# A change to a kernel

A Trainium2 kernel in raw Bass. Each change is traced through the code before it is run; then its result is given, and at the end why.

## The inputs

From the reference program:

~~~python
kernel_name = 'mk_xattn_ffn_d1_seqx_r8_75fbd6'
~~~

The reference program's inputs, by name, type and shape:

~~~text
x: float32 [2, 512, 128]
ctx_1024: float32 [2, 154, 128]
L0_xattn_ln_m_g: float32 [128]
L0_xattn_ln_m_b: float32 [128]
L0_xattn_ln_l_g: float32 [128]
L0_xattn_ln_l_b: float32 [128]
L0_xattn_Wq: float32 [128, 1024]
L0_xattn_Wkv: float32 [128, 2048]
L0_xattn_Wout: float32 [1024, 128]
L0_ffn_Wg: float32 [128, 8]
L0_ffn_W1: float32 [8, 128, 256]
L0_ffn_b1: float32 [8, 256]
L0_ffn_W2: float32 [8, 256, 128]
L0_ffn_b2: float32 [8, 128]
~~~

## The kernel

This version passes the check below. Parts that the changes do not touch are left out, as marked.

~~~python
from contextlib import ExitStack
import concourse.bass as bass
from concourse import mybir
F32 = mybir.dt.float32
F32R = mybir.dt.float32r
ALU = mybir.AluOpType
ACT = mybir.ActivationFunctionType
AX = mybir.AxisListType
P = 128
B, N, D = 2, 512, 128
M = 154
H, HD = 16, 64
PAIRS = H // 2
STEPS = PAIRS * B
J = N + M
JP = J + 2
JH = J // 2
QT = N // P
KT = 6
KP = J // KT
TILES = 2 * QT
CT = 2
CP = M // CT
E, HID, TOPK = 8, 256, 2
HC = HID // P
EPS = 1e-5
SCALE = HD ** -0.5
TURN_A = {n: 2 * n - 3 for n in range(2, TILES)}
PVS = {n: n - 4 for n in range(4, TILES)}
PVS_LATE = {0: KT - 2, 1: KT - 1}
UNITS = {0: "Q", 2: "K0", 4: "K1", 6: "V0", 7: "V1"}
TURN_B = {n: 2 * n - 2 for n in range(1, TILES - 1)}
O_COPY = 2
SPLIT_V = 7
SPLIT_QK = 6
RING = 6
def unit_of(beat, last):
    kind = UNITS.get(beat)
    return None if last and kind and kind[0] in "QK" else kind
def xattn_moe(nc, x, ctx_in, g_m, b_m, g_l, b_l, wq, wkv, wout, wg, w1, b1, w2, b2, out):
    with ExitStack() as stack:
        def sb(name, shape, dt=F32):
            return stack.enter_context(nc.sbuf_tensor(name, shape, dt))
        def ps(name, shape):
            return stack.enter_context(nc.psum_tensor(name, shape, F32))
        def sem(name):
            return stack.enter_context(nc.semaphore(name))
        x_tok = sb("x_tok", [P, B, QT, D])
        ctx_tok = sb("ctx_tok", [CP, B, CT, D])
        rows = sb("rows", [E * HC + 4, P])
        cols = sb("cols", [P, E * HC + 4])
        ident = sb("ident", [P, P])
# ... lines 53 to 55 left out
        moments = sb("moments", [P, B, QT + CT, 2])
        var_eps = sb("var_eps", [P, B, QT + CT])
        rstd = sb("rstd", [P, B, QT + CT])
        normed = sb("normed", [P, B, QT + CT, D])
        kv_t = sb("kv_t", [P, B, JP])
        kv_hi = sb("kv_hi", [P, B, JP], F32R)
        kv_lo = sb("kv_lo", [P, B, JP], F32R)
        wqk_raw = sb("wqk_raw", [P, 2, P])
        wqk_hi = sb("wqk_hi", [P, 2, P], F32R)
        wqk_lo = sb("wqk_lo", [P, 2, P], F32R)
        wv_raw = sb("wv_raw", [P, P])
        wv_hi = sb("wv_hi", [P, P], F32R)
        wv_lo = sb("wv_lo", [P, P], F32R)
        q_st = sb("q_st", [P, B, 2, 2, N], F32R)
        k_pair = sb("k_pair", [P, 2, JP], F32R)
        k_st = sb("k_st", [P, B, 2, JP], F32R)
# ... lines 72 to 78 left out
        wout_sb = sb("wout_sb", [P, PAIRS, D])
        w1_sb = sb("w1_sb", [P, E, HID])
        w1_hi = sb("w1_hi", [P, E, HID], F32R)
        w1_lo = sb("w1_lo", [P, E, HID], F32R)
        w2_sb = sb("w2_sb", [P, E * HC, D])
        wg_sb = sb("wg_sb", [P, E])
        b2_sb = sb("b2_sb", [E, D])
# ... lines 86 to 100 left out
        slots = ps("slots", [P, 2, 2, N])
        turned = ps("turned", [P, 2, N])
        proj = ps("proj", [P, N])
        o_ps = ps("o_ps", [P, N])
        hid_ps = slots[:, :, :, :].rearrange("p a b n -> p (a b) n")
        x_in = [sem(f"x_in{b}") for b in range(B)]
        ctx_loaded = sem("ctx_loaded")
        rows_loaded = sem("rows_loaded")
        wqk_loaded = sem("wqk_loaded")
        wv_loaded = sem("wv_loaded")
        w1_loaded = sem("w1_loaded")
        tail_loaded = sem("tail_loaded")
        consts = sem("consts")
        cols_turned = sem("cols_turned")
        cols_ready = sem("cols_ready")
        setup_p = sem("setup_p")
        setup_v = sem("setup_v")
        var_ready = sem("var_ready")
        rstd_ready = sem("rstd_ready")
        normed_ready = sem("normed_ready")
        norm_turned = sem("norm_turned")
        kv_ready = sem("kv_ready")
        kv_hi_ready = sem("kv_hi_ready")
        kv_lo_ready = sem("kv_lo_ready")
        wqk_hi_ready = sem("wqk_hi_ready")
        wqk_split = sem("wqk_split")
        wv_hi_ready = sem("wv_hi_ready")
        wv_split = sem("wv_split")
# ... lines 129 to 135 left out
        prob_done = sem("prob_done")
        q_hi_done = sem("q_hi_done")
        q_lo_done = sem("q_lo_done")
        q_doubled = sem("q_doubled")
        k_hi_done = sem("k_hi_done")
        k_lo_done = sem("k_lo_done")
        k_stacked = sem("k_stacked")
        v_copied = sem("v_copied")
        turn_ready = sem("turn_ready")
        even_copied = sem("even_copied")
# ... lines 146 to 171 left out
        wq_pair = wq.rearrange("d (r c) -> d r c", c=P)
        wkv_pair = wkv.rearrange("d (r c) -> d r c", c=P)
        def in_step(run):
            def for_engine(eng):
                for b in range(B):
                    run(0, b, b, b, False)
                with eng.Fori(1, PAIRS - 1) as pair:
                    for b in range(B):
                        run(pair, b, 2 * pair + b, B, False)
                for b in range(B):
                    run(PAIRS - 1, b, 2 * (PAIRS - 1) + b, B, b == B - 1)
            return for_engine
        @block.sync
        def _(sp):
            for b in range(B):
                sp.dma_start(x_tok[:, b], x[b].rearrange("(t p) d -> p t d", p=P)).then_inc(x_in[b], 16)
                if b == 0:
                    sp.dma_start(ctx_tok[:, :, :, :].rearrange("p b t d -> p (b t) d"),
                                 ctx_in.rearrange("b (t p) d -> p (b t) d", p=CP)).then_inc(ctx_loaded, 16)
            sp.dma_start(wv_raw[:, :], wkv_pair[:, PAIRS]).then_inc(wv_loaded, 16)
            def load_qk(pair):
                sp.wait_ge(wqk_split, pair)
                sp.dma_start(wqk_raw[:, 0], wq_pair[:, bass.ds(pair, 1)]).then_inc(wqk_loaded, 16)
                sp.dma_start(wqk_raw[:, 1], wkv_pair[:, bass.ds(pair, 1)]).then_inc(wqk_loaded, 16)
            def load_v(pair):
                sp.wait_ge(wv_split, pair)
                sp.dma_start(wv_raw[:, :], wkv_pair[:, bass.ds(pair + PAIRS, 1)]).then_inc(wv_loaded, 16)
            def spread(b, step):
                sp.wait_ge(q_lo_done, 2 * (step + 1))
                for h in range(2):
                    own, other = slice(h * HD, (h + 1) * HD), slice((1 - h) * HD, (2 - h) * HD)
                    sp.dma_start(q_st[other, b, h].bitcast(F32), q_st[own, b, h].bitcast(F32)) \
                      .then_inc(q_doubled, 16)
                sp.wait_ge(k_lo_done, 2 * (step + 1))
                for h in range(2):
                    for part in range(2):
                        sp.dma_start(k_st[part * HD:(part + 1) * HD, b, h, :].bitcast(F32),
                                     k_pair[h * HD:(h + 1) * HD, part, :].bitcast(F32)).then_inc(k_stacked, 16)
            spread(0, 0)
            load_qk(1)
            spread(1, 1)
            load_v(1)
            with sp.Fori(1, PAIRS - 1) as pair:
                spread(0, 2 * pair)
                load_qk(pair + 1)
                spread(1, 2 * pair + 1)
                load_v(pair + 1)
            spread(0, STEPS - 2)
            spread(1, STEPS - 1)
            for b in range(B):
                sp.wait_ge(acc_v, QT * E * (b + 1))
                sp.dma_start(out[b].rearrange("(t p) d -> p t d", p=P), acc[:, b]).then_inc(stored, 16)
            sp.wait_ge(stored, 16 * B)
        @block.tensor
        def _(pe):
            def three(out_ap, st_hi, st_lo, mv_hi, mv_lo):
                pe.matmul(out_ap, st_hi, mv_hi, start=True, stop=False)
                pe.matmul(out_ap, st_hi, mv_lo, start=False, stop=False)
                return pe.matmul(out_ap, st_lo, mv_hi, start=False, stop=True)
            def scores(b, step, n, first):
                h, t, slot = n // QT, n % QT, n % 2
                if n < 2:
                    if first:
                        pe.wait_ge(exp_done, TILES * (step - 1) + n + 7)
                else:
                    pe.wait_ge(exp_done, TILES * step + n - 1)
                if n == 0:
                    pe.wait_ge(q_doubled, 32 * (step + 1))
                    pe.wait_ge(k_stacked, 64 * (step + 1))
                for part in range(2):
                    for half in range(2):
                        mm = pe.matmul(slots[:, slot, half, 0:JH + 1], q_st[:, b, h, part, t * P:(t + 1) * P],
                                       k_st[:, b, h, half * JH:half * JH + JH + 1],
                                       start=(part == 0), stop=(part == 1))
                mm.then_inc(scores_ready, 1)
            def project_q(b):
                three(proj[:, :], wqk_hi[:, 0, :], wqk_lo[:, 0, :], kv_hi[:, b, 0:N], kv_lo[:, b, 0:N]) \
                    .then_inc(q_ready, 1)
            def project_k(b, half):
                at = slice(half * JP // 2, (half + 1) * JP // 2)
                three(proj[:, 0:JP // 2], wqk_hi[:, 1, :], wqk_lo[:, 1, :], kv_hi[:, b, at], kv_lo[:, b, at]) \
                    .then_inc(k_ready, 1)
            def project_v(b, half):
                for k in range(KT // 2):
                    kt = half * KT // 2 + k
                    at = slice(kt * KP, (kt + 1) * KP)
                    mm = three(proj[0:KP, k * P:(k + 1) * P], kv_hi[:, b, at], kv_lo[:, b, at],
                               wv_hi[:, :], wv_lo[:, :])
                mm.then_inc(v_ready, 1)
            def project(pair, b, step, first, last, kind):
                if kind == "Q":
                    if first == 0 and b == 0:
                        pe.wait_ge(k_lo_done, 2)
                        pe.wait_ge(kv_lo_ready, 2)
                    else:
                        pe.wait_ge(v_copied, 2 * step)
                    pe.wait_ge(wqk_split, pair + b + 1)
                    project_q(1 - b)
                elif kind == "K0":
                    pe.wait_ge(q_lo_done, 2 * (step + 2))
                    project_k(1 - b, 0)
                elif kind == "K1":
                    pe.wait_ge(k_lo_done, 2 * (step + 2) - 1)
                    project_k(1 - b, 1)
                elif kind == "V0":
                    if last:
                        pe.wait_ge(v_copied, 2 * step)
                    else:
                        pe.wait_ge(k_lo_done, 2 * (step + 2))
                    pe.wait_ge(wv_split, pair + 1)
                    project_v(b, 0)
                else:
                    pe.wait_ge(v_copied, 2 * step + 1)
                    project_v(b, 1)
            def turn(b, of, i, no_earlier=False):
                kt, h = i // 2, i % 2
                if i < 2:
                    pe.wait_ge(prob_done, TILES * of + QT * (h + 1))
                g = i - 2
                if g >= 0 or not no_earlier:
                    pe.wait_ge(even_copied if g % 2 == 0 else odd_copied, 6 * of + g // 2 + 1)
                for t in range(QT):
                    mm = pe.transpose(turned[0:KP, i % 2, t * P:(t + 1) * P],
                                      probs[:, b, h * QT + t, kt * KP:(kt + 1) * KP], ident[:, :])
                mm.then_inc(turn_ready, 1)
            def pv(b, of, kt, no_earlier=False):
                if kt == 0:
                    pe.wait_ge(v_copied, 2 * (of + 1))
# ... lines 300 to 303 left out
                for h in range(2):
                    mm = pe.matmul(o_ps[h * HD:(h + 1) * HD, :], v_sb[0:KP, b, kt, h * HD:(h + 1) * HD],
                                   ring[0:KP, (2 * kt + h) % RING, :], start=(kt == 0), stop=(kt == KT - 1))
                mm.then_inc(pv_done, 1)
            pe.wait_ge(consts, 1)
            pe.wait_ge(rows_loaded, 16 * 5)
            pe.transpose(o_ps[:, 0:E * HC + 4], rows[:, :], ident[0:E * HC + 4, 0:E * HC + 4]) \
              .then_inc(cols_turned, 1)
            for b in range(B):
                pe.wait_ge(normed_ready, (QT + CT) * (b + 1))
                if b == 1:
                    pe.wait_ge(kv_ready, 3)
                for t in range(QT):
                    pe.transpose(turned[:, 0, t * P:(t + 1) * P], normed[:, b, t, :], ident[:, :])
                for t in range(CT):
                    mm = pe.transpose(turned[:, 1, t * CP:(t + 1) * CP], normed[0:CP, b, QT + t, :],
                                      ident[0:CP, 0:CP])
                mm.then_inc(norm_turned, 1)
                if b == 0:
                    pe.wait_ge(kv_lo_ready, 1)
                    pe.wait_ge(wqk_split, 1)
                    project_q(0)
                    pe.wait_ge(q_lo_done, 2)
                    project_k(0, 0)
                    pe.wait_ge(k_lo_done, 1)
                    project_k(0, 1)
            pe.wait_ge(kv_ready, 5)
            def run(pair, b, step, first, last):
                for n in range(TILES):
                    scores(b, step, n, first)
                    if first >= 1 and n in TURN_A:
                        turn(1 - b, step - 1, TURN_A[n], no_earlier=(first == 1))
                    if n in PVS_LATE and first >= 2:
                        pv(b, step - 2, PVS_LATE[n])
                    if first >= 1 and n in PVS:
                        pv(1 - b, step - 1, PVS[n], no_earlier=(first == 1))
                    if unit_of(n, last):
                        project(pair, b, step, first, last, unit_of(n, last))
                    if first >= 1 and n in TURN_B:
                        turn(1 - b, step - 1, TURN_B[n], no_earlier=(first == 1))
            in_step(run)(pe)
            def out_project(b, bank):
                for t in range(QT):
                    for r in range(PAIRS):
                        mm = pe.matmul(bank[:, t * P:(t + 1) * P], o_t[:, b, r, t * P:(t + 1) * P],
                                       wout_sb[:, r, :], start=(r == 0), stop=(r == PAIRS - 1))
                mm.then_inc(out_proj, 1)
            def turn_x2(b):
                pe.wait_ge(normed_ready, B * (QT + CT) + QT * (b + 1))
                if b:
                    pe.wait_ge(acc_ready, 1)
                for t in range(QT):
                    mm = pe.transpose(proj[:, t * P:(t + 1) * P], normed[:, b, t, :], ident[:, :])
                mm.then_inc(x2_turned, 1)
            def logits(b):
                pe.wait_ge(x2_copied, b + 1)
                pe.wait_ge(o_copied, STEPS) if b == 0 else pe.wait_ge(score_copied, 1)
                for t in range(QT):
                    mm = pe.matmul(o_ps[:, t * E:(t + 1) * E], kv_t[:, b, t * P:(t + 1) * P], wg_sb[:, :],
                                   start=True, stop=True)
                mm.then_inc(logits_ready, 1)
            def bias_term(b):
                pe.wait_ge(score_ready, b + 1)
                for t in range(QT):
                    mm = pe.transpose(o_ps[0:E, t * P:(t + 1) * P], score[:, b, t, :], ident[:, :])
                mm.then_inc(score_turned, 1)
                pe.wait_ge(score_copied, b + 1)
                pe.wait_ge(x2_lo, b + 1)
                for t in range(QT):
                    mm = pe.matmul(proj[:, t * P:(t + 1) * P], score_t[:, b, t * P:(t + 1) * P],
                                   b2_sb[:, :], start=True, stop=True)
                mm.then_inc(bias_ready, 1)
            def hidden(g):
                b, e = g // E, g % E
# ... lines 378 to 388 left out
            def expert_out(g):
                e = g % E
                if g >= 2:
                    pe.wait_ge(acc_v, QT * (g - 1))
                elif g == 0:
                    pe.wait_ge(odd_copied, 6 * STEPS)
                pe.wait_ge(relu_done, HC * (g + 1))
                for t in range(QT):
                    for c in range(HC):
                        mm = pe.matmul(turned[:, g % 2, t * P:(t + 1) * P],
                                       ring[:, (g * HC + c) % RING, t * P:(t + 1) * P],
                                       w2_sb[:, e * HC + c, :], start=(c == 0), stop=(c == HC - 1))
                mm.then_inc(y_ready, 1)
# ... lines 402 to 426 left out
            expert_out(B * E - 1)
        @block.scalar
        def _(act):
            act.dma_start(rows[0:E * HC, :], b1.rearrange("e (c p) -> (e c) p", p=P)).then_inc(rows_loaded, 16)
            for n, v in enumerate([g_l, b_l, g_m, b_m]):
                act.dma_start(rows[E * HC + n:E * HC + n + 1, :], v.rearrange("(a d) -> a d", a=1)) \
                   .then_inc(rows_loaded, 16)
            act.dma_start(wqk_raw[:, 0], wq_pair[:, 0]).then_inc(wqk_loaded, 16)
            act.dma_start(wqk_raw[:, 1], wkv_pair[:, 0]).then_inc(wqk_loaded, 16)
            act.dma_start(w1_sb[:, :, :], w1.rearrange("e d h -> d e h")).then_inc(w1_loaded, 16)
            act.dma_start(wout_sb[:, :, :], wout.rearrange("(r p) d -> p r d", p=P)).then_inc(tail_loaded, 16)
            act.dma_start(w2_sb[:, :, :], w2.rearrange("e (c p) d -> p (e c) d", p=P)).then_inc(tail_loaded, 16)
            act.dma_start(wg_sb[:, :], wg).then_inc(tail_loaded, 16)
            act.dma_start(b2_sb[:, :], b2).then_inc(tail_loaded, 16)
            def split_qk(n):
                act.wait_ge(wqk_loaded, 32 * (n + 1))
                act.copy(wqk_hi[:, :, :], wqk_raw[:, :, :]).then_inc(wqk_hi_ready, 1)
            def split_v(n):
                act.wait_ge(wv_loaded, 16 * (n + 1))
                act.copy(wv_hi[:, :], wv_raw[:, :]).then_inc(wv_hi_ready, 1)
            def q_high(b, step):
                act.wait_ge(q_ready, step + 1)
                for h in range(2):
                    own = slice(h * HD, (h + 1) * HD)
                    act.activation(q_st[own, b, h, 0, :], proj[own, :], ACT.Copy, scale=SCALE) \
                       .then_inc(q_hi_done, 1)
            def k_high(step, half, none_before=False):
                act.wait_ge(k_ready, 2 * step + half + 1)
                if half == 0 and not none_before:
                    act.wait_ge(k_stacked, 64 * step)
                at = slice(half * JP // 2, (half + 1) * JP // 2)
                act.copy(k_pair[:, 0, at], proj[:, 0:JP // 2]).then_inc(k_hi_done, 1)
            def copy_v(b, step, half):
                act.wait_ge(v_ready, 2 * step + half + 1)
                kts = slice(half * KT // 2, (half + 1) * KT // 2)
                act.copy(v_sb[0:KP, b, kts].rearrange("p k c -> p (k c)"), proj[0:KP, 0:KT // 2 * P]) \
                   .then_inc(v_copied, 1)
            def copy_turned(of, i, no_earlier):
                act.wait_ge(turn_ready, 2 * KT * of + i + 1)
                if not (no_earlier and i < RING):
                    act.wait_ge(pv_done, KT * of + (i - RING) // 2 + 1)
                act.copy(ring[0:KP, i % RING, :], turned[0:KP, i % 2, :]).then_inc(even_copied, 1)
            act.wait_ge(cols_turned, 1)
            act.copy(cols[:, :], o_ps[:, 0:E * HC + 4]).then_inc(cols_ready, 1)
            split_qk(0)
            split_v(0)
            act.wait_ge(kv_ready, 3)
            act.copy(kv_hi[:, 0, :], kv_t[:, 0, :]).then_inc(kv_hi_ready, 1)
            q_high(0, 0)
            k_high(0, 0, none_before=True)
            k_high(0, 1)
            act.wait_ge(kv_ready, 5)
            act.copy(kv_hi[:, 1, :], kv_t[:, 1, :]).then_inc(kv_hi_ready, 1)
            def run(pair, b, step, first, last):
                for n in range(TILES):
                    kind = unit_of(n, last)
                    act.wait_ge(max_done, TILES * step + n + 1)
                    act.activation(probs[:, b, n, :].rearrange("p (a n) -> p a n", a=2),
                                   slots[:, n % 2, :, 0:JH], ACT.Exp, bias=neg_max[:, b, n:n + 1],
                                   accum_out=sums[:, b, n:n + 1]).then_inc(exp_done, 1)
                    if kind == "Q":
                        q_high(1 - b, step + 1)
                    elif kind and kind[0] == "K":
                        k_high(step + 1, int(kind[1]))
                    elif kind:
                        copy_v(b, step, int(kind[1]))
                    if first >= 1 and n in TURN_B:
                        copy_turned(step - 1, TURN_B[n], first == 1)
                    if b == 1 and n == SPLIT_V and not last:
                        act.wait_ge(v_ready, 2 * (step + 1))
                        split_v(pair + 1)
                    if b == 0 and n == SPLIT_QK and not (first == B and isinstance(pair, int)):
                        act.wait_ge(k_ready, 2 * (step + 2))
                        split_qk(pair + 1)
# ... lines 501 to 503 left out
            def gate_exp_of(b):
                act.wait_ge(gate_sub, b + 1)
                act.activation(g_exp[:, b], g_sub[:, b], ACT.Exp).then_inc(gate_exp, 1)
            def copy_x2(b):
                act.wait_ge(x2_turned, b + 1)
                act.copy(kv_t[:, b, 0:N], proj[:, :]).then_inc(x2_copied, 1)
                act.copy(kv_hi[:, b, 0:N], proj[:, :]).then_inc(x2_hi, 1)
            def relu(n):
                act.wait_ge(hid_ready, n + 1)
                if n >= RING:
                    act.wait_ge(y_ready, (n - RING) // HC + 1)
                act.activation(ring[:, n % RING, :], hid_ps[:, n % 4, :], ACT.Relu,
                               bias=cols[:, n % (E * HC):n % (E * HC) + 1]).then_inc(relu_done, 1)
            def copy_scores(b):
                act.wait_ge(score_turned, b + 1)
                act.copy(score_t[:, b, :], o_ps[0:E, :]).then_inc(score_copied, 1)
# ... lines 520 to 532 left out
        def _(dve):
            own = [0]
            def chained(op):
                op.then_inc(setup_v, 1)
                own[0] += 1
                dve.wait_ge(setup_v, own[0])
            def moments_of(b, tiles):
                for n, tile in tiles:
                    ins = dve.bn_stats(stats[0:tile.shape[0], b, n, :], tile)
                chained(ins)
                for n, tile in tiles:
                    ins = dve.bn_aggr(moments[0:tile.shape[0], b, n, :], stats[0:tile.shape[0], b, n, :])
                chained(ins)
            def apply_norm(b, tiles):
                for n, tile in tiles:
                    r = tile.shape[0]
                    dve.tensor_scalar(normed[0:r, b, n, :], tile, moments[0:r, b, n, 0:1],
                                      rstd[0:r, b, n:n + 1], ALU.subtract, ALU.mult).then_inc(normed_ready, 1)
            def q_low(b, step):
                for h in range(2):
                    own = slice(h * HD, (h + 1) * HD)
                    dve.wait_ge(q_hi_done, 2 * step + h + 1)
                    dve.scalar_tensor_tensor(q_st[own, b, h, 1, :], proj[own, :], SCALE,
                                             q_st[own, b, h, 0, :].bitcast(F32), ALU.mult, ALU.subtract) \
                       .then_inc(q_lo_done, 1)
            def k_low(step, half, none_before=False):
                dve.wait_ge(k_hi_done, 2 * step + half + 1)
                if half == 0 and not none_before:
                    dve.wait_ge(k_stacked, 64 * step)
                at = slice(half * JP // 2, (half + 1) * JP // 2)
                dve.tensor_tensor(k_pair[:, 1, at], proj[:, 0:JP // 2], k_pair[:, 0, at].bitcast(F32),
                                  ALU.subtract).then_inc(k_lo_done, 1)
            chained(dve.memset(moments[:, :, :, :], 1.0))
            dve.memset(kv_t[:, :, J:JP], 0.0).then_inc(kv_ready, 1)
            for b in range(B):
                if b == 0:
                    pass
                dve.wait_ge(x_in[b], 16)
                dve.wait_ge(ctx_loaded, 16)
                tiles = [(t, x_tok[:, b, t, :]) for t in range(QT)] + \
                        [(QT + t, ctx_tok[:, b, t, :]) for t in range(CT)]
                moments_of(b, tiles)
                dve.tensor_scalar(var_eps[:, b, 0:QT], moments[:, b, 0:QT, 1], 1.0 + EPS, EPS * EPS,
                                  ALU.mult, ALU.add).then_inc(var_ready, 1)
                dve.tensor_scalar(var_eps[:, b, QT:QT + CT], moments[:, b, QT:QT + CT, 1], EPS, None,
                                  ALU.add).then_inc(var_ready, 1)
                if b == 0:
                    dve.wait_ge(wqk_hi_ready, 1)
                    dve.tensor_tensor(wqk_lo[:, :, :], wqk_raw[:, :, :], wqk_hi[:, :, :].bitcast(F32),
                                      ALU.subtract).then_inc(wqk_split, 1)
                    dve.wait_ge(wv_hi_ready, 1)
                    dve.tensor_tensor(wv_lo[:, :], wv_raw[:, :], wv_hi[:, :].bitcast(F32),
                                      ALU.subtract).then_inc(wv_split, 1)
                dve.wait_ge(rstd_ready, b + 1)
                apply_norm(b, tiles)
                dve.wait_ge(norm_turned, b + 1)
                if b == 0:
                    dve.wait_ge(cols_ready, 1)
                g = E * HC
                dve.tensor_scalar(kv_t[:, b, 0:N], turned[:, 0, :], cols[:, g:g + 1], cols[:, g + 1:g + 2],
                                  ALU.mult, ALU.add).then_inc(kv_ready, 1)
                dve.tensor_scalar(kv_t[:, b, N:J], turned[:, 1, 0:M], cols[:, g + 2:g + 3],
                                  cols[:, g + 3:g + 4], ALU.mult, ALU.add).then_inc(kv_ready, 1)
                dve.wait_ge(kv_hi_ready, b + 1)
                dve.tensor_tensor(kv_lo[:, b, :], kv_t[:, b, :], kv_hi[:, b, :].bitcast(F32), ALU.subtract) \
                   .then_inc(kv_lo_ready, 1)
                if b == 0:
                    q_low(0, 0)
                    k_low(0, 0, none_before=True)
                    k_low(0, 1)
            def copy_turned(of, i, no_earlier):
                dve.wait_ge(turn_ready, 2 * KT * of + i + 1)
                if not (no_earlier and i < RING):
                    dve.wait_ge(pv_done, KT * of + (i - RING) // 2 + 1)
                dve.tensor_copy(ring[0:KP, i % RING, :], turned[0:KP, i % 2, :]).then_inc(odd_copied, 1)
            def reciprocal(b, step, n):
                dve.wait_ge(exp_done, TILES * step + n + 1)
                dve.reciprocal(recips[:, b, n:n + 1], sums[:, b, n:n + 1]).then_inc(recip_done, 1)
            def copy_output(b, of, pair):
                dve.wait_ge(pv_done, KT * (of + 1))
                if isinstance(pair, int):
                    to = o_t[:, b, pair, :]
                else:
                    to = o_t[:, b, bass.ds(pair, 1), :].rearrange("p a n -> p (a n)")
                dve.tensor_copy(to, o_ps[:, :]).then_inc(o_copied, 1)
            def run(pair, b, step, first, last):
                for n in range(TILES):
                    kind = unit_of(n, last)
                    dve.wait_ge(scores_ready, TILES * step + n + 1)
                    dve.tensor_reduce(neg_max[:, b, n:n + 1], slots[:, n % 2, :, 0:JH], AX.XY, ALU.max,
                                      negate=True).then_inc(max_done, 1)
                    if first >= 1 and n in TURN_A:
                        copy_turned(step - 1, TURN_A[n], first == 1)
                    if n >= 1:
                        reciprocal(b, step, n - 1)
                    elif first >= 1:
                        reciprocal(1 - b, step - 1, TILES - 1)
                    before = unit_of(n - 1, last)
                    if before == "Q":
                        q_low(1 - b, step + 1)
                    elif before and before[0] == "K":
                        k_low(step + 1, int(before[1]))
                    if n == O_COPY and first >= 2:
                        copy_output(b, step - 2, pair - 1)
                    if b == 1 and n == SPLIT_V and not last:
                        dve.wait_ge(wv_hi_ready, pair + 2)
                        dve.tensor_tensor(wv_lo[:, :], wv_raw[:, :], wv_hi[:, :].bitcast(F32),
                                          ALU.subtract).then_inc(wv_split, 1)
                    if b == 0 and n == SPLIT_QK and not (first == B and isinstance(pair, int)):
                        dve.wait_ge(wqk_hi_ready, pair + 2)
                        dve.tensor_tensor(wqk_lo[:, :, :], wqk_raw[:, :, :], wqk_hi[:, :, :].bitcast(F32),
                                          ALU.subtract).then_inc(wqk_split, 1)
            in_step(run)(dve)
            reciprocal(1, STEPS - 1, TILES - 1)
            copy_output(0, STEPS - 2, PAIRS - 1)
            def x1_and_moments(b, bank):
                dve.wait_ge(out_proj, b + 1)
                dve.tensor_tensor(acc[:, b].rearrange("p t d -> p (t d)"), bank,
                                  x_tok[:, b].rearrange("p t d -> p (t d)"), ALU.add).then_inc(x1_ready, 1)
                dve.wait_ge(x1_ready, b + 1)
                moments_of(b, [(t, acc[:, b, t, :]) for t in range(QT)])
                dve.tensor_scalar(var_eps[:, b, 0:QT], moments[:, b, 0:QT, 1], EPS, None, ALU.add) \
                   .then_inc(var_ready, 1)
            def norm_x1(b):
                dve.wait_ge(rstd_ready, B + b + 1)
                apply_norm(b, [(t, acc[:, b, t, :]) for t in range(QT)])
            def split_x2(b):
                dve.wait_ge(x2_hi, b + 1)
                dve.tensor_tensor(kv_lo[:, b, 0:N], proj[:, :], kv_hi[:, b, 0:N].bitcast(F32),
                                  ALU.subtract).then_inc(x2_lo, 1)
            def gate_start(b):
                dve.wait_ge(logits_ready, b + 1)
                lg = o_ps[:, 0:QT * E].rearrange("p (t e) -> p t e", e=E)
                chained(dve.tensor_reduce(g_neg[:, b, :], lg, AX.X, ALU.max))
                dve.tensor_tensor(g_sub[:, b], lg, g_neg[:, b, :].unsqueeze(2).to_broadcast([P, QT, E]),
                                  ALU.subtract).then_inc(gate_sub, 1)
# ... lines 669 to 691 left out
            def add_bias(b):
                dve.wait_ge(bias_ready, b + 1)
                dve.tensor_tensor(acc[:, b].rearrange("p t d -> p (t d)"), proj[:, :],
                                  acc[:, b].rearrange("p t d -> p (t d)"), ALU.add).then_inc(acc_ready, 1)
                dve.wait_ge(acc_ready, b + 1)
# ... lines 697 to 727 left out
        def _(pool):
            ones = pool.memset(ident[:, :], 0.0)
            ones.then_inc(setup_p, 1)
            pool.memset(earlier[:, :, :], 1.0).then_inc(setup_p, 1)
            pool.memset(half_power[:, :], -0.5).then_inc(setup_p, 1)
            pool.wait_ge(setup_p, 3)
            pool.affine_select(out=ident[:, :], in_=ident[:, :], compare_op=ALU.not_equal, fill=1.0,
                               base=0, pattern=[[-1, P]], channel_multiplier=1).then_inc(consts, 1)
            pool.affine_select(out=earlier[:, :, :], in_=earlier[:, :, :], compare_op=ALU.is_ge, fill=0.0,
                               base=-1, pattern=[[1, E], [-1, E]], channel_multiplier=0).then_inc(consts, 1)
            for b in range(B):
                pool.wait_ge(var_ready, 2 * (b + 1))
                pool.tensor_tensor(rstd[:, b, :], var_eps[:, b, :], half_power[:, :], ALU.pow) \
                    .then_inc(rstd_ready, 1)
            def run(pair, b, step, first, last):
                for n in range(TILES):
                    pool.wait_ge(recip_done, TILES * step + n + 1)
                    pool.tensor_tensor(probs[:, b, n, :], probs[:, b, n, :],
                                       recips[:, b, n:n + 1].to_broadcast([P, J]), ALU.mult) \
                        .then_inc(prob_done, 1)
            in_step(run)(pool)
            def split_w1(e):
                pool.tensor_copy(w1_hi[:, e, :], w1_sb[:, e, :]).then_inc(w1_hi_ready, 1)
                pool.wait_ge(w1_hi_ready, e + 1)
                pool.tensor_tensor(w1_lo[:, e, :], w1_sb[:, e, :], w1_hi[:, e, :].bitcast(F32), ALU.subtract) \
                    .then_inc(w1_split, 1)
            def scale_of(b):
                pool.wait_ge(var_ready, 2 * B + b + 1)
                pool.tensor_tensor(rstd[:, b, 0:QT], var_eps[:, b, 0:QT], half_power[:, 0:QT], ALU.pow) \
                    .then_inc(rstd_ready, 1)
            pool.wait_ge(w1_loaded, 16)
            for e in range(5):
                split_w1(e)
            scale_of(0)
            for e in range(5, E):
                split_w1(e)
            scale_of(1)
_INS = ['x', 'ctx_1024', 'L0_xattn_ln_m_g', 'L0_xattn_ln_m_b', 'L0_xattn_ln_l_g', 'L0_xattn_ln_l_b',
        'L0_xattn_Wq', 'L0_xattn_Wkv', 'L0_xattn_Wout', 'L0_ffn_Wg', 'L0_ffn_W1', 'L0_ffn_b1',
        'L0_ffn_W2', 'L0_ffn_b2']
def kernel(**inputs):
# ... lines 769 to 774 left out
    for name in _INS:
        a = _np.ascontiguousarray(inputs[name])
        arrays[f"in_{name}"] = a
        args.append(nc.dram_tensor(f"in_{name}", a.shape, _mybir.dt.from_np(a.dtype), kind="ExternalInput").ap())
    out = nc.dram_tensor("out_0", (B, N, D), _mybir.dt.float32, kind="ExternalOutput").ap()
# ... lines 780 to 783 left out
~~~

## The check

Each version is built for the chip and then run in the instruction-level simulator with its race detector on. The run must end, and the outputs must be finite and agree with the reference within bounds. A version can fail by a data race, a semaphore race, a deadlock, NaN or inf, wrong values, a read of memory that it has not written, or a refusal by the build. The simulator fills memory that was never written with NaN and refuses most reads of bytes that still belong to an earlier tile.

## Change 1, to the kernel above

~~~diff
--- before.py
+++ after.py
@@ -102,6 +102,7 @@
         turned = ps("turned", [P, 2, N])
         proj = ps("proj", [P, N])
         o_ps = ps("o_ps", [P, N])
+        first_k = [slots[:, 0, half, :] for half in range(2)]
         hid_ps = slots[:, :, :, :].rearrange("p a b n -> p (a b) n")
         x_in = [sem(f"x_in{b}") for b in range(B)]
         ctx_loaded = sem("ctx_loaded")
@@ -118,6 +119,7 @@
         var_ready = sem("var_ready")
         rstd_ready = sem("rstd_ready")
         normed_ready = sem("normed_ready")
+        normed1_ready = sem("normed1_ready")
         norm_turned = sem("norm_turned")
         kv_ready = sem("kv_ready")
         kv_hi_ready = sem("kv_hi_ready")
@@ -136,10 +138,9 @@
         prob_done = sem("prob_done")
         q_hi_done = sem("q_hi_done")
         q_lo_done = sem("q_lo_done")
-        q_doubled = sem("q_doubled")
+        spread_done = [sem(f"spread_done{h}") for h in range(2)]
         k_hi_done = sem("k_hi_done")
         k_lo_done = sem("k_lo_done")
-        k_stacked = sem("k_stacked")
         v_copied = sem("v_copied")
         turn_ready = sem("turn_ready")
         even_copied = sem("even_copied")
@@ -188,6 +189,7 @@
                 if b == 0:
                     sp.dma_start(ctx_tok[:, :, :, :].rearrange("p b t d -> p (b t) d"),
                                  ctx_in.rearrange("b (t p) d -> p (b t) d", p=CP)).then_inc(ctx_loaded, 16)
+            sp.dma_start(rows[0:E * HC, :], b1.rearrange("e (c p) -> (e c) p", p=P)).then_inc(rows_loaded, 16)
             sp.dma_start(wv_raw[:, :], wkv_pair[:, PAIRS]).then_inc(wv_loaded, 16)
             def load_qk(pair):
                 sp.wait_ge(wqk_split, pair)
@@ -196,19 +198,30 @@
             def load_v(pair):
                 sp.wait_ge(wv_split, pair)
                 sp.dma_start(wv_raw[:, :], wkv_pair[:, bass.ds(pair + PAIRS, 1)]).then_inc(wv_loaded, 16)
+            def double_q(b, h, step):
+                sp.wait_ge(q_lo_done, 2 * step + h + 1)
+                own, other = slice(h * HD, (h + 1) * HD), slice((1 - h) * HD, (2 - h) * HD)
+                sp.dma_start(q_st[other, b, h].bitcast(F32), q_st[own, b, h].bitcast(F32)) \
+                  .then_inc(spread_done[h], 16)
+            def stack_k(b, h, step):
+                sp.wait_ge(k_lo_done, 2 * (step + 1))
+                for part in range(2):
+                    sp.dma_start(k_st[part * HD:(part + 1) * HD, b, h, :].bitcast(F32),
+                                 k_pair[h * HD:(h + 1) * HD, part, :].bitcast(F32)).then_inc(spread_done[h], 16)
             def spread(b, step):
-                sp.wait_ge(q_lo_done, 2 * (step + 1))
                 for h in range(2):
-                    own, other = slice(h * HD, (h + 1) * HD), slice((1 - h) * HD, (2 - h) * HD)
-                    sp.dma_start(q_st[other, b, h].bitcast(F32), q_st[own, b, h].bitcast(F32)) \
-                      .then_inc(q_doubled, 16)
-                sp.wait_ge(k_lo_done, 2 * (step + 1))
+                    double_q(b, h, step)
                 for h in range(2):
-                    for part in range(2):
-                        sp.dma_start(k_st[part * HD:(part + 1) * HD, b, h, :].bitcast(F32),
-                                     k_pair[h * HD:(h + 1) * HD, part, :].bitcast(F32)).then_inc(k_stacked, 16)
-            spread(0, 0)
+                    stack_k(b, h, step)
+            for h in range(2):
+                stack_k(0, h, 0)
+                double_q(0, h, 0)
             load_qk(1)
+            sp.dma_start(w1_sb[:, :, :], w1.rearrange("e d h -> d e h")).then_inc(w1_loaded, 16)
+            sp.dma_start(wout_sb[:, :, :], wout.rearrange("(r p) d -> p r d", p=P)).then_inc(tail_loaded, 16)
+            sp.dma_start(w2_sb[:, :, :], w2.rearrange("e (c p) d -> p (e c) d", p=P)).then_inc(tail_loaded, 16)
+            sp.dma_start(wg_sb[:, :], wg).then_inc(tail_loaded, 16)
+            sp.dma_start(b2_sb[:, :], b2).then_inc(tail_loaded, 16)
             spread(1, 1)
             load_v(1)
             with sp.Fori(1, PAIRS - 1) as pair:
@@ -235,9 +248,10 @@
                         pe.wait_ge(exp_done, TILES * (step - 1) + n + 7)
                 else:
                     pe.wait_ge(exp_done, TILES * step + n - 1)
-                if n == 0:
-                    pe.wait_ge(q_doubled, 32 * (step + 1))
-                    pe.wait_ge(k_stacked, 64 * (step + 1))
+                if n == 1 and not first:
+                    pe.wait_ge(kv_lo_ready, 2 * B)
+                if t == 0:
+                    pe.wait_ge(spread_done[h], 48 * (step + 1))
                 for part in range(2):
                     for half in range(2):
                         mm = pe.matmul(slots[:, slot, half, 0:JH + 1], q_st[:, b, h, part, t * P:(t + 1) * P],
@@ -247,9 +261,9 @@
             def project_q(b):
                 three(proj[:, :], wqk_hi[:, 0, :], wqk_lo[:, 0, :], kv_hi[:, b, 0:N], kv_lo[:, b, 0:N]) \
                     .then_inc(q_ready, 1)
-            def project_k(b, half):
+            def project_k(b, half, bank=proj):
                 at = slice(half * JP // 2, (half + 1) * JP // 2)
-                three(proj[:, 0:JP // 2], wqk_hi[:, 1, :], wqk_lo[:, 1, :], kv_hi[:, b, at], kv_lo[:, b, at]) \
+                three(bank[:, 0:JP // 2], wqk_hi[:, 1, :], wqk_lo[:, 1, :], kv_hi[:, b, at], kv_lo[:, b, at]) \
                     .then_inc(k_ready, 1)
             def project_v(b, half):
                 for k in range(KT // 2):
@@ -261,8 +275,8 @@
             def project(pair, b, step, first, last, kind):
                 if kind == "Q":
                     if first == 0 and b == 0:
-                        pe.wait_ge(k_lo_done, 2)
-                        pe.wait_ge(kv_lo_ready, 2)
+                        pe.wait_ge(kv_lo_ready, 2 * B)
+                        pe.wait_ge(q_lo_done, 2)
                     else:
                         pe.wait_ge(v_copied, 2 * step)
                     pe.wait_ge(wqk_split, pair + b + 1)
@@ -309,25 +323,23 @@
             pe.wait_ge(rows_loaded, 16 * 5)
             pe.transpose(o_ps[:, 0:E * HC + 4], rows[:, :], ident[0:E * HC + 4, 0:E * HC + 4]) \
               .then_inc(cols_turned, 1)
-            for b in range(B):
-                pe.wait_ge(normed_ready, (QT + CT) * (b + 1))
-                if b == 1:
-                    pe.wait_ge(kv_ready, 3)
-                for t in range(QT):
-                    pe.transpose(turned[:, 0, t * P:(t + 1) * P], normed[:, b, t, :], ident[:, :])
+            def turn_inputs(b, bank):
+                for t in range(QT):
+                    pe.transpose(bank[:, 0, t * P:(t + 1) * P], normed[:, b, t, :], ident[:, :])
                 for t in range(CT):
-                    mm = pe.transpose(turned[:, 1, t * CP:(t + 1) * CP], normed[0:CP, b, QT + t, :],
+                    mm = pe.transpose(bank[:, 1, t * CP:(t + 1) * CP], normed[0:CP, b, QT + t, :],
                                       ident[0:CP, 0:CP])
                 mm.then_inc(norm_turned, 1)
-                if b == 0:
-                    pe.wait_ge(kv_lo_ready, 1)
-                    pe.wait_ge(wqk_split, 1)
-                    project_q(0)
-                    pe.wait_ge(q_lo_done, 2)
-                    project_k(0, 0)
-                    pe.wait_ge(k_lo_done, 1)
-                    project_k(0, 1)
-            pe.wait_ge(kv_ready, 5)
+            pe.wait_ge(normed_ready, QT + CT)
+            turn_inputs(0, turned)
+            pe.wait_ge(kv_lo_ready, 1)
+            pe.wait_ge(wqk_split, 1)
+            project_k(0, 0, first_k[0])
+            pe.wait_ge(kv_lo_ready, 2)
+            project_k(0, 1, first_k[1])
+            project_q(0)
+            pe.wait_ge(normed1_ready, QT + CT)
+            turn_inputs(1, slots[:, 1])
             def run(pair, b, step, first, last):
                 for n in range(TILES):
                     scores(b, step, n, first)
@@ -349,7 +361,7 @@
                                        wout_sb[:, r, :], start=(r == 0), stop=(r == PAIRS - 1))
                 mm.then_inc(out_proj, 1)
             def turn_x2(b):
-                pe.wait_ge(normed_ready, B * (QT + CT) + QT * (b + 1))
+                pe.wait_ge(normed_ready, QT + CT + QT * (b + 1))
                 if b:
                     pe.wait_ge(acc_ready, 1)
                 for t in range(QT):
@@ -427,17 +439,11 @@
             expert_out(B * E - 1)
         @block.scalar
         def _(act):
-            act.dma_start(rows[0:E * HC, :], b1.rearrange("e (c p) -> (e c) p", p=P)).then_inc(rows_loaded, 16)
+            act.dma_start(wqk_raw[:, 1], wkv_pair[:, 0]).then_inc(wqk_loaded, 16)
+            act.dma_start(wqk_raw[:, 0], wq_pair[:, 0]).then_inc(wqk_loaded, 16)
             for n, v in enumerate([g_l, b_l, g_m, b_m]):
                 act.dma_start(rows[E * HC + n:E * HC + n + 1, :], v.rearrange("(a d) -> a d", a=1)) \
                    .then_inc(rows_loaded, 16)
-            act.dma_start(wqk_raw[:, 0], wq_pair[:, 0]).then_inc(wqk_loaded, 16)
-            act.dma_start(wqk_raw[:, 1], wkv_pair[:, 0]).then_inc(wqk_loaded, 16)
-            act.dma_start(w1_sb[:, :, :], w1.rearrange("e d h -> d e h")).then_inc(w1_loaded, 16)
-            act.dma_start(wout_sb[:, :, :], wout.rearrange("(r p) d -> p r d", p=P)).then_inc(tail_loaded, 16)
-            act.dma_start(w2_sb[:, :, :], w2.rearrange("e (c p) d -> p (e c) d", p=P)).then_inc(tail_loaded, 16)
-            act.dma_start(wg_sb[:, :], wg).then_inc(tail_loaded, 16)
-            act.dma_start(b2_sb[:, :], b2).then_inc(tail_loaded, 16)
             def split_qk(n):
                 act.wait_ge(wqk_loaded, 32 * (n + 1))
                 act.copy(wqk_hi[:, :, :], wqk_raw[:, :, :]).then_inc(wqk_hi_ready, 1)
@@ -450,12 +456,13 @@
                     own = slice(h * HD, (h + 1) * HD)
                     act.activation(q_st[own, b, h, 0, :], proj[own, :], ACT.Copy, scale=SCALE) \
                        .then_inc(q_hi_done, 1)
-            def k_high(step, half, none_before=False):
+            def k_high(step, half, none_before=False, bank=proj):
                 act.wait_ge(k_ready, 2 * step + half + 1)
                 if half == 0 and not none_before:
-                    act.wait_ge(k_stacked, 64 * step)
+                    for h in range(2):
+                        act.wait_ge(spread_done[h], 48 * step)
                 at = slice(half * JP // 2, (half + 1) * JP // 2)
-                act.copy(k_pair[:, 0, at], proj[:, 0:JP // 2]).then_inc(k_hi_done, 1)
+                act.copy(k_pair[:, 0, at], bank[:, 0:JP // 2]).then_inc(k_hi_done, 1)
             def copy_v(b, step, half):
                 act.wait_ge(v_ready, 2 * step + half + 1)
                 kts = slice(half * KT // 2, (half + 1) * KT // 2)
@@ -470,13 +477,15 @@
             act.copy(cols[:, :], o_ps[:, 0:E * HC + 4]).then_inc(cols_ready, 1)
             split_qk(0)
             split_v(0)
-            act.wait_ge(kv_ready, 3)
-            act.copy(kv_hi[:, 0, :], kv_t[:, 0, :]).then_inc(kv_hi_ready, 1)
+            def inputs_high(b):
+                for i, at in enumerate([slice(0, N), slice(N, JP)]):
+                    act.wait_ge(kv_ready, 2 * b + i + 2)
+                    act.copy(kv_hi[:, b, at], kv_t[:, b, at]).then_inc(kv_hi_ready, 1)
+            inputs_high(0)
+            k_high(0, 0, none_before=True, bank=first_k[0])
+            k_high(0, 1, bank=first_k[1])
             q_high(0, 0)
-            k_high(0, 0, none_before=True)
-            k_high(0, 1)
-            act.wait_ge(kv_ready, 5)
-            act.copy(kv_hi[:, 1, :], kv_t[:, 1, :]).then_inc(kv_hi_ready, 1)
+            inputs_high(1)
             def run(pair, b, step, first, last):
                 for n in range(TILES):
                     kind = unit_of(n, last)
@@ -555,51 +564,52 @@
                     dve.scalar_tensor_tensor(q_st[own, b, h, 1, :], proj[own, :], SCALE,
                                              q_st[own, b, h, 0, :].bitcast(F32), ALU.mult, ALU.subtract) \
                        .then_inc(q_lo_done, 1)
-            def k_low(step, half, none_before=False):
+            def k_low(step, half, none_before=False, bank=proj):
                 dve.wait_ge(k_hi_done, 2 * step + half + 1)
                 if half == 0 and not none_before:
-                    dve.wait_ge(k_stacked, 64 * step)
+                    for h in range(2):
+                        dve.wait_ge(spread_done[h], 48 * step)
                 at = slice(half * JP // 2, (half + 1) * JP // 2)
-                dve.tensor_tensor(k_pair[:, 1, at], proj[:, 0:JP // 2], k_pair[:, 0, at].bitcast(F32),
+                dve.tensor_tensor(k_pair[:, 1, at], bank[:, 0:JP // 2], k_pair[:, 0, at].bitcast(F32),
                                   ALU.subtract).then_inc(k_lo_done, 1)
             chained(dve.memset(moments[:, :, :, :], 1.0))
             dve.memset(kv_t[:, :, J:JP], 0.0).then_inc(kv_ready, 1)
+            def input_tiles(b):
+                return [(t, x_tok[:, b, t, :]) for t in range(QT)] + \
+                       [(QT + t, ctx_tok[:, b, t, :]) for t in range(CT)]
             for b in range(B):
-                if b == 0:
-                    pass
                 dve.wait_ge(x_in[b], 16)
                 dve.wait_ge(ctx_loaded, 16)
-                tiles = [(t, x_tok[:, b, t, :]) for t in range(QT)] + \
-                        [(QT + t, ctx_tok[:, b, t, :]) for t in range(CT)]
-                moments_of(b, tiles)
+                moments_of(b, input_tiles(b))
                 dve.tensor_scalar(var_eps[:, b, 0:QT], moments[:, b, 0:QT, 1], 1.0 + EPS, EPS * EPS,
                                   ALU.mult, ALU.add).then_inc(var_ready, 1)
                 dve.tensor_scalar(var_eps[:, b, QT:QT + CT], moments[:, b, QT:QT + CT, 1], EPS, None,
                                   ALU.add).then_inc(var_ready, 1)
-                if b == 0:
-                    dve.wait_ge(wqk_hi_ready, 1)
-                    dve.tensor_tensor(wqk_lo[:, :, :], wqk_raw[:, :, :], wqk_hi[:, :, :].bitcast(F32),
-                                      ALU.subtract).then_inc(wqk_split, 1)
-                    dve.wait_ge(wv_hi_ready, 1)
-                    dve.tensor_tensor(wv_lo[:, :], wv_raw[:, :], wv_hi[:, :].bitcast(F32),
-                                      ALU.subtract).then_inc(wv_split, 1)
-                dve.wait_ge(rstd_ready, b + 1)
-                apply_norm(b, tiles)
+            dve.wait_ge(rstd_ready, 1)
+            apply_norm(0, input_tiles(0))
+            dve.wait_ge(wqk_hi_ready, 1)
+            dve.tensor_tensor(wqk_lo[:, :, :], wqk_raw[:, :, :], wqk_hi[:, :, :].bitcast(F32),
+                              ALU.subtract).then_inc(wqk_split, 1)
+            dve.wait_ge(wv_hi_ready, 1)
+            dve.tensor_tensor(wv_lo[:, :], wv_raw[:, :], wv_hi[:, :].bitcast(F32),
+                              ALU.subtract).then_inc(wv_split, 1)
+            def inputs_low(b, bank):
                 dve.wait_ge(norm_turned, b + 1)
-                if b == 0:
-                    dve.wait_ge(cols_ready, 1)
                 g = E * HC
-                dve.tensor_scalar(kv_t[:, b, 0:N], turned[:, 0, :], cols[:, g:g + 1], cols[:, g + 1:g + 2],
+                dve.tensor_scalar(kv_t[:, b, 0:N], bank[:, 0, :], cols[:, g:g + 1], cols[:, g + 1:g + 2],
                                   ALU.mult, ALU.add).then_inc(kv_ready, 1)
-                dve.tensor_scalar(kv_t[:, b, N:J], turned[:, 1, 0:M], cols[:, g + 2:g + 3],
+                dve.tensor_scalar(kv_t[:, b, N:J], bank[:, 1, 0:M], cols[:, g + 2:g + 3],
                                   cols[:, g + 3:g + 4], ALU.mult, ALU.add).then_inc(kv_ready, 1)
-                dve.wait_ge(kv_hi_ready, b + 1)
-                dve.tensor_tensor(kv_lo[:, b, :], kv_t[:, b, :], kv_hi[:, b, :].bitcast(F32), ALU.subtract) \
-                   .then_inc(kv_lo_ready, 1)
-                if b == 0:
-                    q_low(0, 0)
-                    k_low(0, 0, none_before=True)
-                    k_low(0, 1)
+                for i, at in enumerate([slice(0, N), slice(N, JP)]):
+                    dve.wait_ge(kv_hi_ready, 2 * b + i + 1)
+                    dve.tensor_tensor(kv_lo[:, b, at], kv_t[:, b, at], kv_hi[:, b, at].bitcast(F32),
+                                      ALU.subtract).then_inc(kv_lo_ready, 1)
+            dve.wait_ge(cols_ready, 1)
+            inputs_low(0, turned)
+            k_low(0, 0, none_before=True, bank=first_k[0])
+            k_low(0, 1, bank=first_k[1])
+            q_low(0, 0)
+            inputs_low(1, slots[:, 1])
             def copy_turned(of, i, no_earlier):
                 dve.wait_ge(turn_ready, 2 * KT * of + i + 1)
                 if not (no_earlier and i < RING):
@@ -739,6 +749,12 @@
                 pool.wait_ge(var_ready, 2 * (b + 1))
                 pool.tensor_tensor(rstd[:, b, :], var_eps[:, b, :], half_power[:, :], ALU.pow) \
                     .then_inc(rstd_ready, 1)
+            pool.wait_ge(rstd_ready, B)
+            for n in range(QT + CT):
+                tile = x_tok[:, 1, n, :] if n < QT else ctx_tok[:, 1, n - QT, :]
+                r = tile.shape[0]
+                pool.tensor_scalar(normed[0:r, 1, n, :], tile, moments[0:r, 1, n, 0:1],
+                                   rstd[0:r, 1, n:n + 1], ALU.subtract, ALU.mult).then_inc(normed1_ready, 1)
             def run(pair, b, step, first, last):
                 for n in range(TILES):
                     pool.wait_ge(recip_done, TILES * step + n + 1)
~~~

### Trace

1. The hunks, in order.
   - `first_k`: names for banks `slots[:, 0, 0]` and `slots[:, 0, 1]`.
   - Semaphores: `normed1_ready` is added. `q_doubled` and `k_stacked` become `spread_done[0]` and `spread_done[1]`.
   - SP: the `b1` rows load moves here. `double_q` and `stack_k` replace the body of `spread`. Step 0 is issued K first. The weight loads follow `load_qk(1)`.
   - PE `scores`: a `kv_lo_ready` wait at n=1 of step 0, and a `spread_done[h]` wait at t=0, which is n=0 and n=4.
   - PE projections: `project_k` takes a bank, and the first Q waits on `kv_lo_ready` 4 and `q_lo_done` 2.
   - PE prologue: K goes before Q, and batch 1 is turned into `slots[:, 1]`. `turn_x2` waits on a lower count.
   - ACT: loads reordered, `kv_hi` copied in two parts, K before Q.
   - DVE: statistics of both batches come first, `kv_lo` is made in two parts, and banks become parameters.
   - Pool: normalizes batch 1.

2. Do the moved loads still meet their counts? `rows_loaded` gets 16 from SP and 64 from ACT. PE waits for `16 * 5`, which needs every one, so mixing is harmless. `wqk_loaded` gets two increments and `split_qk(0)` waits for 32. The next pair of loads sits behind `wqk_split` 1, which DVE raises after ACT has made `wqk_hi`. Both hold. `tail_loaded` keeps its four increments and `w1_loaded` its one.

3. Does Pool read finished bytes for batch 1? DVE raises `var_ready` to 4 only after `bn_aggr` was chained through `setup_v`, and after `x_in[1]` and `ctx_loaded`. Pool waits `var_ready` 4, writes `rstd[:, 1]`, then waits `pool.wait_ge(rstd_ready, B)`. All operands are in SBUF, so the rule against Pool touching PSUM is kept. PE waits `normed1_ready` 6 before turning. In the tail, DVE's `normed_ready` stands at 6 and gains 4 per batch, so `QT + CT + QT * (b + 1)` gives 10 and 14. These close.

4. The input split. `kv_ready` counts 1 for the memset, then 2 and 3 for batch 0, 4 and 5 for batch 1. `inputs_high(b)` waits `2 * b + i + 2`, giving 2, 3, 4, 5. DVE waits `kv_hi_ready` 1 to 4 and raises `kv_lo_ready` 1 to 4. `project_k(0, 0)` reads columns 0:334 after `kv_lo_ready` 1, which covers 0:512. `project_k(0, 1)` reads 334:668 after 2, which covers all. Padding columns 666:668 come from the memset. This is sound.

5. Can the borrowed score banks collide? Bank `slots[:, 0, 0]` is written by PE, then read by ACT after `k_ready` 1, then by DVE after `k_hi_done` 1. Bank `slots[:, 0, 1]` follows the same chain with count 2. `scores` at n=0 overwrites them after `spread_done[0]` reaches 48. At step 0 that needs both `stack_k(0, 0, 0)` copies, which were issued after `k_lo_done` 2, provided no later increment fills the count. The only step 1 sources need PE's Q projection, which comes after this wait. It closes.

6. Banks `slots[:, 1]` hold batch 1's turned inputs. `scores` at n=1, step 0, has `if n == 1 and not first` and waits `kv_lo_ready` 4, which follows DVE's reads of both banks. `in_step` passes `first = 0` only at step 0, so that is the only trip needing it. The removed `kv_ready` 5 wait also guarded `turned`; PE's wait for `kv_lo_ready` 4 comes before any later `turn`. Closed.

7. Can the prologue hang? PE gives K0, K1, then Q. ACT consumes K0, K1, then Q, and DVE does the same. The K results are in separate banks, so no projection waits for a predecessor. SP needs `k_lo_done` 2, then `q_lo_done` 1 and 2, which match DVE's order. PE's second turn needs only Pool. DVE's `inputs_low(1, ...)` comes before its run loop, as does ACT's `inputs_high(1)`. No cycle is found.

8. Now the merged semaphore. Per step and per h, `double_q` adds 16 and `stack_k` adds 32, so 48 is the right total. The question is whether an increment of step 1 can reach `spread_done[1]` before step 0's have all arrived. Previously PE waited on both totals at n=0, before it issued the next step's Q projection. Now `if t == 0: pe.wait_ge(spread_done[h], 48 * (step + 1))` waits on h=0 at n=0 and on h=1 only at n=4.

9. First trip by hand. SP issues `stack_k(0, 0, 0)`, `double_q(0, 0, 0)`, `stack_k(0, 1, 0)` and `double_q(0, 1, 0)`. The last two functions give three DMAs, each adding 16 to `spread_done[1]`. PE passes n=0 on `spread_done[0]` 48 alone. Unit "Q" is at beat 0, so PE then waits `kv_lo_ready` 4, `q_lo_done` 2 and `wqk_split` 1, and runs `project_q(1)`. ACT does `q_high(1, 1)` after exp 0. DVE does `q_low(1, 1)` in beat 1, raising `q_lo_done` to 3 and 4.

10. SP meanwhile passed `load_qk(1)` on `wqk_split` 1 and issued the weight loads, none of which waits. In `spread(1, 1)` it meets `q_lo_done` 4 and issues `double_q(1, 1, 1)`, another 16 on `spread_done[1]`. Nothing on this path has waited for `spread_done[1]` to reach 48. The waits for 48 on h=1 are in ACT and DVE at K0 (beats 2 and 3) and in PE at n=4. All come after the Q work that releases this DMA.

11. Does one queue order them? All are SP DMAs. The Trainium skill's DMA page says completion is not FIFO per issuing engine. It also says that two DMAs in flight sharing one semaphore can let a wait pass before the earlier has landed. So the count can hold, say, 32 plus part of step 0's third copy plus part of step 1's Q copy. The wait for 48 is then met by different increments.

12. Does a middle trip repair it? At step s, `double_q(1 - b, 1, s + 1)` again needs only PE past n=0, and so only `spread_done[0]`. `load_qk` and `load_v` wait for weight splits of the same or earlier beats, not for the h=1 total. The hole recurs. On the last step no next Q exists, so only there is it absent. For h=0 every next increment does follow PE's wait at n=0.

13. Consequence: PE could read `k_st[:, b, 1]` or `q_st[:, b, 1]` before the copies land, and ACT or DVE could overwrite `k_pair` under a copy. Usual timing hides this, since several beats pass. The values would likely be right, but the ordering is not established.

14. Weighing. The borrowed banks, two-part inputs and Pool normalization hold. The one fault found is the shared count `spread_done[1]`, first at step 0, where step 1's Q copy can contribute to the wait for 48. The ordering is absent on every schedule, while actual stale data is only possible. The forecast is a semaphore race on `spread_done[1]`. `hidden` and other left-out lines do not bear on it.

Verdict before the run: it fails with a semaphore race (chance of passing: 17 in 100).

### Result

The version failed with a semaphore race.

~~~text
SemaphoreRace: Activation (I-1746) waits for semaphore $136 spread_done1 >= 48, which can be met by SP (I-63) (incremented it to 16), SP (I-64) (incremented it to 32), SP (I-66) (incremented it to 48) and also by SP (I-64) (incremented it to 32), SP (I-66) (incremented it to 48), SP (I-78) (incremented it to 64): on hardware the wait may pass after either.
~~~

## Trying a fix

Steps 9 and 10 found it: I-63, I-64 and I-66 are step 0's three `spread_done1` copies, and I-78 is `double_q(1, 1, 1)`, which can stand in for one at Activation's wait for 48. SP must order later copies after the earlier total; PE's late h=1 wait can stay.

~~~diff
--- before.py
+++ after.py
@@ -210,4 +210,5 @@
                                  k_pair[h * HD:(h + 1) * HD, part, :].bitcast(F32)).then_inc(spread_done[h], 16)
             def spread(b, step):
+                sp.wait_ge(spread_done[1], 48 * step)
                 for h in range(2):
                     double_q(b, h, step)
~~~

Every call of `spread` has a step of at least 1, so SP now waits for all `48 * step` earlier increments on h=1 before adding another. Later increments are then ordered after the counted ones for PE, ACT and DVE alike. For h=0, PE's wait at n=0 already does this. The awaited DMAs are already issued and need nothing more, so no deadlock is expected. A second, hidden fault in the reordered prologue is the main risk. Chance of passing: 89 in 100.

The patched version passed the check.

The pass confirms that waiting for `48 * step` in SP cures the shared count and that no second fault shows; the patched version was not run on a chip. The split per `h` and PE's wait at n=4 stay. The patch orders slightly more than the fault needs: the h=0 Q copy also waits for h=1. Placing the wait before the h=1 call of `double_q` would leave that h=0 copy free (not run). The order need not come from SP: a PE wait for both totals at n=0 would give it too (not run).

## Why change 1 failed

An uncounted increment is safe if ordered after the wait or after the increments that the wait counted; here neither held. The Trainium skill's DMA page says that copies in flight sharing a semaphore can satisfy a wait early. The old kernel's n=0 waits on `q_doubled` and `k_stacked` preceded the next Q projection. A chip is exposed too: ACT could overwrite `k_pair` while a copy still reads it (not run).

The trace in hindsight. The forecast of a semaphore race was right. Steps 8 to 11 decided it and hold, and the message's ACT wait is the K0 wait of step 10. The borrowed banks, the two-part inputs and Pool's normalization passed unchanged in the patched version's run. The recurrence in step 12 was not reported separately, and the stale data in step 13 was not observed. The verdict did not rest on left-out lines.

To carry over. When DMA semaphores are merged or a wait on one is moved later, check for each wait whether every increment that it does not count is ordered after the wait or after the increments that it counts. One way to get this is to release the next round's first DMA only after some engine has waited for the full earlier total.
